# A change to a kernel

A Trainium2 kernel in raw Bass. Each change is traced through the code before it is run; then its result is given, and at the end why.

## The inputs

The reference program's inputs, by name, type and shape:

~~~text
x: float32 [4, 1024, 512]
cond_1024: float32 [4, 512]
mask_BxS_bf1: bool [4, 1024]
L0_cond_torus_dist: float32 [1, 1024, 1024]
L0_cond_ln1_g: float32 [512]
L0_cond_ln1_b: float32 [512]
L0_cond_Wqkv: float32 [512, 1536]
L0_cond_Wout: float32 [512, 512]
L0_cond_torus_scale: float32 [16]
L0_cond_ln2_g: float32 [512]
L0_cond_ln2_b: float32 [512]
L0_cond_W1: float32 [512, 2048]
L0_cond_b1: float32 [2048]
L0_cond_W2: float32 [2048, 512]
L0_cond_b2: float32 [512]
L0_cond_Wt: float32 [512, 1024]
L0_cond_bt: float32 [1024]
L1_cond_g1: float32 [512]
L1_cond_w_ada1: float32 [1024, 512]
L1_cond_b_ada1: float32 [1024]
L1_cond_w_qkv: float32 [1536, 512]
L1_cond_b_qkv: float32 [1536]
L1_cond_w_proj: float32 [512, 512]
L1_cond_b_proj: float32 [512]
L1_cond_g2: float32 [512]
L1_cond_w_ada2: float32 [1024, 512]
L1_cond_b_ada2: float32 [1024]
L1_cond_w_fc1: float32 [2048, 512]
L1_cond_b_fc1: float32 [2048]
L1_cond_w_fc2: float32 [512, 2048]
L1_cond_b_fc2: float32 [512]
~~~

## The kernel

This version passes the check below. Parts that the changes do not touch are left out, as marked.

~~~python
from contextlib import ExitStack
import concourse.bass as bass
from concourse import mybir
F32, F32R, BF16, U8 = mybir.dt.float32, mybir.dt.float32r, mybir.dt.bfloat16, mybir.dt.uint8
ACT, ALU, AX = mybir.ActivationFunctionType, mybir.AluOpType, mybir.AxisListType
P = 128
B, L, D, H, F = 4, 1024, 512, 16, 2048
HD = D // H
T = B * L
DC, FC, LT = D // P, F // P, L // P
BLK = 512
NBLK, TPB = T // BLK, BLK // P
NT = T // P
INV_SQRT_HD = float(HD) ** -0.5
LN_EPS, RMS_EPS, Q_EPS = 1e-5, 1e-6, 1e-5
ROUND = 12582912.0
# ... lines 17 to 20 left out
    def up(self, by=1):
        self.n += by
        return self.h, by
class Engine:
    def __init__(self, e, own):
        self.e, self.own, self.seen = e, own, {}
    def wait_ge(self, sem, value):
        value += sem.base
        if value > self.seen.get(sem, 0):
            self.e.wait_ge(sem.h, value)
            self.seen[sem] = value
    def settle(self):
        self.wait_ge(self.own, self.own.n - self.own.base)
class Ring:
    def __init__(self, bufs):
        self.bufs, self.n, self.freed, self.at = bufs, 0, [()] * len(bufs), {}
    def take(self, eng, key, *freed):
        k = self.n % len(self.bufs)
        self.n += 1
        for sem, value in self.freed[k]:
            eng.wait_ge(sem, value)
        self.freed[k] = freed
        self.at[key] = self.bufs[k]
        return self.bufs[k]
class Loads:
    def __init__(self, bufs, sems):
        self.bufs, self.sems, self.n, self.freed, self.at = bufs, sems, 0, [()] * len(bufs), {}
    def take(self, eng, key, n_dma, *freed):
        k = self.n % len(self.bufs)
        self.n += 1
        for sem, value in self.freed[k]:
            eng.wait_ge(sem, value)
        self.freed[k] = freed
        self.at[key] = self.bufs[k], self.sems[k], self.sems[k].n - self.sems[k].base + 16 * n_dma
        return self.bufs[k], self.sems[k]
    def ready(self, eng, key):
        buf, sem, value = self.at[key]
        eng.wait_ge(sem, value)
        return buf
# ... lines 60 to 62 left out
    def room(self, eng, i):
        k, before = i % len(self.bufs), i // len(self.bufs)
        eng.wait_ge(self.sems[k], 16 * self.n_dma * before)
        return self.bufs[k]
    def of(self, i):
        k = i % len(self.bufs)
        return self.bufs[k], self.sems[k]
    def done(self, eng):
        for sem in self.sems:
            eng.wait_ge(sem, sem.n - sem.base)
# ... lines 73 to 77 left out
        self.sp = Engine(nc.sync, self.new_sem())
# ... lines 79 to 83 left out
        self.K, self.nc, self.name, self.sems, self.n = K, K.nc, name, [], 0
# ... lines 85 to 92 left out
    def sem(self):
        s = self.K.spare.pop(0) if self.K.spare else self.K.new_sem()
        s.base = s.n
        self.sems.append(s)
        return s
    def sb(self, name, shape, dt=F32):
        return self.ctx.enter_context(self.nc.sbuf_tensor(f"{name}", shape, dt))
    def ps(self, name, shape, dt=F32):
        return self.ctx.enter_context(self.nc.psum_tensor(f"{name}", shape, dt))
    def ring(self, name, n, shape, dt=F32):
        return Ring([self.sb(f"{name}{i}", shape, dt) for i in range(n)])
    def ps_ring(self, name, n, shape, dt=F32):
        return Ring([self.ps(f"{name}{i}", shape, dt) for i in range(n)])
    def loads(self, name, n, shape, dt=F32):
        return Loads([self.sb(f"{name}{i}", shape, dt) for i in range(n)], [self.sem() for _ in range(n)])
    def stores(self, name, n, shape, dt=F32, n_dma=1):
        return Stores([self.sb(f"{name}{i}", shape, dt) for i in range(n)], [self.sem() for _ in range(n)], n_dma)
# ... lines 110 to 113 left out
    nc, a, pe, dve, act, pool, sp = K.nc, K.a, K.pe, K.dve, K.act, K.pool, K.sp
# ... lines 115 to 119 left out
        hi = [S.sb(f"hThi{i}", [P, DC, BLK], F32R) for i in range(2)]
        lo = [S.sb(f"hTlo{i}", [P, DC, BLK], F32R) for i in range(2)]
# ... lines 122 to 124 left out
        qst = S.stores("qstage", 4, [P, 2, BLK], F32R, 2)
        vst = S.stores("vstage", 2, [P, D])
        ps_r = S.ps_ring("pA", 7, [P, BLK])
# ... lines 128 to 133 left out
        s_var, s_pow, s_x, s_turned, s_hT, s_hi, s_lo = (S.sem() for _ in range(7))
        s_mm, s_qhi, s_qlo, s_v = (S.sem() for _ in range(4))
        x_rows = a["x"].rearrange("b l d -> (b l) d")
        N_CONST = 7
        def load_x(i):
            x, s = xs.take(sp, i, 1, (s_turned, DC * (i + 1)))
            nc.sync.dma_start(x[:], x_rows[i * BLK:(i + 1) * BLK, :].rearrange("(t p) d -> p t d", p=P)).then_inc(*s.up(16))
# ... lines 141 to 169 left out
        def turn(i):
            x = xs.at[i][0]
            pe.wait_ge(s_x, i + 1)
            for c in range(DC):
                ps = ps_r.take(pe, ("turned", i, c), (s_hT, DC * i + c + 1))
                for t in range(TPB):
                    op = nc.tensor.transpose(ps[:, t * P:(t + 1) * P], x[:, t, c * P:(c + 1) * P], K.ident[:])
                op.then_inc(*s_turned.up())
# ... lines 178 to 266 left out
        def low_half(i):
            dve.wait_ge(s_hi, i + 1)
            if i >= 2:
                dve.wait_ge(s_mm, (2 * DC + TPB) * (i - 1))
            nc.vector.tensor_tensor(lo[i % 2][:], hT[:], hi[i % 2][:], ALU.subtract).then_inc(*s_lo.up())
# ... lines 272 to 323 left out
PAIR, GRP = 2, 4
QW = L // 4
HALF = LT // 2
# ... lines 327 to 330 left out
    nc, a, pe, dve, act, pool, sp = K.nc, K.a, K.pe, K.dve, K.act, K.pool, K.sp
    bias = lay == 0
# ... lines 333 to 341 left out
        pT = [S.sb(f"PT{n_}{i}", [P, LT, L]) for i in range(2)]
# ... lines 343 to 347 left out
        pt_r = S.ps_ring(f"pt{n_}", 3, [P, HALF, P])
# ... lines 349 to 430 left out
        def turn(s):
            sn = sn_b[s % 5]
            pe.wait_ge(s_exp, s + 1)
            for g in range(2):
                ps = pt_r.take(pe, ("turn", s, g), copied(s, g))
                for i in range(HALF):
                    op = nc.tensor.transpose(ps[:, i, :], sn[:, (g * HALF + i) * P:(g * HALF + i + 1) * P], K.ident[:])
                op.then_inc(*s_turn.up())
# ... lines 439 to 541 left out
def rstd_start(K, v, var, scale, eps, s_var):
    K.nc.vector.tensor_scalar(v, var, scale, eps, ALU.mult, ALU.add).then_inc(*s_var.up())
def rstd_pow(K, r, v, s_pow):
    K.nc.gpsimd.tensor_tensor(r, v, K.mhalf[:, 0:1], ALU.pow).then_inc(*s_pow.up())
def rstd_end(K, v, r, t):
    nc, dve = K.nc, K.dve
    nc.vector.tensor_scalar(t, r, r, v, ALU.mult, ALU.mult).then_inc(*dve.own.up())
    dve.settle()
    nc.vector.tensor_scalar(t, t, -0.5, 1.5, ALU.mult, ALU.add).then_inc(*dve.own.up())
    dve.settle()
    nc.vector.tensor_tensor(r, r, t, ALU.mult).then_inc(*dve.own.up())
    dve.settle()
SRC = {"qkv": "w_qkvT", "proj": "w_projT", "fc1": "w_fc1T", "fc2": "w_fc2T", "ada1": "w_ada1T", "ada2": "w_ada2T"}
SHAPE = {"qkv": (D, 3 * D), "proj": (D, D), "fc1": (D, F), "fc2": (F, D), "ada1": (D, 2 * D), "ada2": (D, 2 * D)}
# ... lines 556 to 558 left out
    rows, cols = SHAPE[n]
# ... lines 560 to 565 left out
    nc, a, pe, dve, act, pool, sp = K.nc, K.a, K.pe, K.dve, K.act, K.pool, K.sp
    outer = ExitStack()
    with outer:
        sb = lambda name, shape, dt=F32: outer.enter_context(nc.sbuf_tensor(name, shape, dt))
# ... lines 570 to 574 left out
def stage_outproj(K, w1h, w1l, w2h, w2l, raw_b):
    nc, a, pe, dve, act, pool, sp = K.nc, K.a, K.pe, K.dve, K.act, K.pool, K.sp
    with Stage(K, "C") as S:
# ... lines 578 to 580 left out
        o_l, x_l = S.loads("oC", 3, [P, D]), S.loads("xC", 4, [P, D])
# ... lines 582 to 585 left out
        st = [S.sb(f"statC{i}", [P, 12]) for i in range(4)]
        hT = [S.sb(f"hTC{i}", [P, DC, P]) for i in range(2)]
        hi, lo = S.stores("hChi", 3, [P, DC, P], F32R), S.stores("hClo", 3, [P, DC, P], F32R)
# ... lines 589 to 591 left out
        s_To, s_oh, s_ol, s_mm, s_x, s_var, s_pow, s_xh, s_Tx, s_hT, s_hi, s_lo, s_xb = (S.sem() for _ in range(13))
# ... lines 593 to 597 left out
        def load_w(j):
            src, _, _, kc, n = pieces_w[j]
            buf, s = raw.take(sp, j, 1, (s_wlo, j + 1))
            nc.sync.dma_start(buf[:].rearrange("p (c n) -> p c n", n=n), src.rearrange("(c p) n -> p c n", p=P)).then_inc(*s.up(16))
        def split_hi(j):
            _, hi_w, _, _, n = pieces_w[j]
            buf = raw.ready(act, j)
            nc.scalar.activation(hi_w, buf[:].rearrange("p (c n) -> p c n", n=n), ACT.Copy).then_inc(*s_whi.up())
        def split_lo(j):
            _, hi_w, lo_w, _, n = pieces_w[j]
            dve.wait_ge(s_whi, j + 1)
            nc.vector.tensor_tensor(lo_w, raw.at[j][0][:].rearrange("p (c n) -> p c n", n=n), hi_w, ALU.subtract).then_inc(*s_wlo.up())
        def load_tile(i):
            rows = slice(i * P, (i + 1) * P)
# ... lines 612 to 615 left out
        def sync_program():
# ... lines 617 to 622 left out
            for s in range(NT + 4):
# ... lines 624 to 632 left out
                if 0 <= s - 4 < NT:
                    i = s - 4
                    rows = slice(i * P, (i + 1) * P)
# ... lines 636 to 641 left out
        def tensor_program():
            for s in range(NT + 4):
                if s < NT:
                    ps, o = po_r.take(pe, s, (s_ol, s + 1)), o_l.ready(pe, s)
# ... lines 646 to 648 left out
                if 0 <= s - 1 < NT:
                    i = s - 1
                    ps = pm_r.take(pe, i, (s_x, i + 1))
# ... lines 652 to 657 left out
                if 0 <= s - 3 < NT:
                    i = s - 3
                    ps = px_r.take(pe, i, (s_hT, i + 1))
# ... lines 661 to 664 left out
        def scalar_program():
            split_hi(0)
            split_hi(1)
            for s in range(NT + 4):
# ... lines 669 to 675 left out
                if 0 <= s - 3 < NT:
# ... lines 677 to 681 left out
                    for c in range(DC):
                        op = nc.scalar.activation(hT[i % 2][:, c, :], px_r.at[i][:, c * P:(c + 1) * P], ACT.Identity,
                                                  bias=b2[:, c:c + 1], scale=g2[:, c:c + 1])
                    op.then_inc(*s_hT.up())
        def vector_program():
# ... lines 687 to 721 left out
        def gpsimd_program():
# ... lines 723 to 740 left out
def stage_fc0(K, w1h, w1l, w2h, w2l, raw_b):
    nc, a, pe, dve, act, pool, sp = K.nc, K.a, K.pe, K.dve, K.act, K.pool, K.sp
    LAG = 2
    with Stage(K, "M") as S:
# ... lines 745 to 752 left out
        x_l = S.loads("xM", 4, [P, D])
# ... lines 754 to 764 left out
        s_asum, s_tot, s_totr, s_tern, s_raw, s_cn, s_cT, s_cq, s_ada, s_emb, s_embr = (S.sem() for _ in range(11))
# ... lines 766 to 772 left out
        at = {}
        n_raw = n_tern = 0
        for kind, i, n, c, piece in work:
# ... lines 776 to 782 left out
        def load_h2(i):
            cols = slice(i * BLK, (i + 1) * BLK)
# ... lines 785 to 787 left out
        def sync_work(kind, i, n, c, piece):
# ... lines 789 to 799 left out
            rows, cols, wide = piece
# ... lines 801 to 805 left out
        def sync_store(kind, i, n, c, piece):
            if kind != "tern" or n.startswith("ada"):
                return
            rows, cols, wide = piece
# ... lines 810 to 814 left out
        def sync_program():
# ... lines 816 to 821 left out
            for u in range(N_STEP):
# ... lines 823 to 832 left out
                if f == 4:
                    for t in range(TPB):
                        rows = slice(i * BLK + t * P, i * BLK + (t + 1) * P)
# ... lines 836 to 844 left out
        def store_x2(i):
            for t in range(TPB):
                rows = slice(i * BLK + t * P, i * BLK + (t + 1) * P)
# ... lines 848 to 853 left out
        def fc1(u):
            i, f = divmod(u, FC)
            h, l = hi_l.ready(pe, i), lo_l.ready(pe, i)
            ps = pf_r.take(pe, u, (s_gf, u + 1))
# ... lines 858 to 903 left out
        def scalar_program():
            act.wait_ge(s_b1, 16)
            for u in range(N_STEP):
# ... lines 907 to 914 left out
                nc.scalar.activation(gh[u % 3][:], gf[u % 2][:], ACT.Copy).then_inc(*s_gh.up())
        def vector_work(kind, i, n, c, piece):
            q = [m for _, m in TERN_ORDER].index(n)
            if kind == "sum":
                buf = raw.ready(dve, (kind, n, c))
                if c == 0 and q:
                    dve.wait_ge(s_tot, q)
                nc.vector.tensor_reduce(asum[:, c:c + 1], buf[:], AX.X, ALU.add, apply_absolute_value=True).then_inc(*s_asum.up())
                dve.wait_ge(s_asum, s_asum.n - s_asum.base)
                nc.vector.engine_nop().then_inc(*s_raw.up())
            elif kind == "mean":
                rows, cols = SHAPE[n]
                w = K.wmean[:, i:i + 1]
                dve.wait_ge(s_tot, q + 1)
                nc.vector.tensor_reduce(w, misc[:, 0:len(pieces(n))], AX.X, ALU.add).then_inc(*s_totr.up())
                dve.wait_ge(s_totr, q + 1)
                nc.vector.tensor_scalar(w, w, 1.0 / (rows * cols), Q_EPS, ALU.mult, ALU.max).then_inc(*dve.own.up())
                dve.settle()
                nc.vector.reciprocal(wsc[:], w).then_inc(*dve.own.up())
                dve.settle()
            elif kind == "tern":
                buf, k = raw.ready(dve, (kind, n, c)), at["store", n, c]
                nc.vector.tensor_scalar(buf[:], buf[:], wsc[:], ROUND, ALU.mult, ALU.add).then_inc(*dve.own.up())
                dve.settle()
                nc.vector.tensor_scalar(buf[:], buf[:], ROUND, 1.0, ALU.subtract, ALU.min).then_inc(*dve.own.up())
                dve.settle()
# ... lines 941 to 946 left out
                nc.vector.tensor_scalar(tern.of(k)[0][:], buf[:], -1.0, None, ALU.max).then_inc(*s_tern.up())
                dve.wait_ge(s_tern, k + 1)
                nc.vector.engine_nop().then_inc(*s_raw.up())
            else:
# ... lines 951 to 953 left out
                for r in half_rows:
                    nc.vector.tensor_scalar(ct2[r, j:j + 1], cm2[r, :], K.wmean[r, i:i + 1], 1.0 / 127.0, ALU.mult, ALU.mult).then_inc(*dve.own.up())
                dve.settle()
                for half, r in enumerate(half_rows):
                    nc.vector.scalar_tensor_tensor(cn2[r, :], misc[r, :], ct2[r, j:j + 1], cn2[r, :],
                                                   ALU.mult, ALU.add).then_inc(*s_embr.up())
                    dve.wait_ge(s_embr, 2 * j + half + 1)
                    nc.vector.tensor_scalar(cn2[r, :], cn2[r, :], 1.0 if half == 0 else 0.0, None, ALU.add).then_inc(*s_emb.up())
        tern_of = {k: (n, c) for (kind, n, c), k in at.items() if kind == "store"}
# ... lines 963 to 966 left out
            dve.wait_ge(sem, 16 * before)
        def vector_program():
            dve.wait_ge(s_cond, 32)
            for r in half_rows:
                nc.vector.tensor_reduce(cm2[r, :], cn2[r, :], AX.X, ALU.max, apply_absolute_value=True).then_inc(*dve.own.up())
            dve.settle()
            for r in half_rows:
                nc.vector.tensor_scalar(cm2[r, :], cm2[r, :], Q_EPS, None, ALU.max).then_inc(*dve.own.up())
            dve.settle()
            nc.vector.reciprocal(cs[:], cm).then_inc(*dve.own.up())
            dve.settle()
            nc.vector.tensor_scalar(cs[:], cs[:], 127.0, None, ALU.mult).then_inc(*dve.own.up())
            dve.settle()
            nc.vector.tensor_scalar(cn, cn, cs[:, 0:1], ROUND, ALU.mult, ALU.add).then_inc(*dve.own.up())
            dve.settle()
            nc.vector.tensor_scalar(cn, cn, ROUND, 127.0, ALU.subtract, ALU.min).then_inc(*s_cn.up())
            dve.wait_ge(s_cT, 1)
            nc.vector.tensor_copy(cqT[:], misc[:, 0:DC * B].rearrange("p (c b) -> p c b", b=B)).then_inc(*s_cq.up())
            for u in range(N_STEP + LAG):
                if u < N_STEP:
                    dve.wait_ge(s_gh, u + 1)
                    if u >= 3:
                        dve.wait_ge(s_f2, TPB * (u - 2))
                    nc.vector.tensor_tensor(gl[u % 3][:], gf[u % 2][:], gh[u % 3][:], ALU.subtract).then_inc(*s_gl.up())
                i, f = divmod(u - LAG, FC)
                if u >= LAG and f == FC - 1:
                    for t in range(TPB):
                        x = x_l.ready(dve, (i, t))
                        dve.wait_ge(s_f2, TPB * (u - LAG) + t + 1)
                        nc.vector.tensor_tensor(x[:], pacc[t][:], x[:], ALU.add).then_inc(*s_x2.up())
                    dve.wait_ge(s_bpb, 16)
                    for t in range(TPB):
                        k = TPB * i + t
                        dve.wait_ge(s_x2, k + 1)
                        if k:
                            dve.wait_ge(s_xbst, 16 * k)
                        nc.vector.tensor_tensor(xb2[:], x_l.at[i, t][0][:], bpb[:], ALU.add).then_inc(*s_xb.up())
                if u < len(work):
                    vector_work(*work[u])
        sync_program()
# ... lines 1007 to 1012 stand in the diff
    nc.sync.dma_start(gg[:], K.a[f"L1_cond_g{i}"].partition_broadcast(P)).then_inc(*s_g.up(16))
    def load(b):
        nc.sync.dma_start(G[:, b, :], K.emb_s[i][b, 0, :].partition_broadcast(P)).then_inc(*s_b[b].up(16))
        nc.sync.dma_start(Sh[:, b, :], K.emb_s[i][b, 1, :].partition_broadcast(P)).then_inc(*s_b[b].up(16))
    def ready(b, s_G):
        K.pool.wait_ge(s_g, 16)
        K.pool.wait_ge(s_b[b], 32)
        nc.gpsimd.tensor_tensor(G[:, b, :], G[:, b, :], gg[:], ALU.mult).then_inc(*s_G.up())
    return G, Sh, load, ready
def step_of(K, src, step, sc, s_step):
    nc, dve = K.nc, K.dve
    nc.vector.tensor_reduce(step, src, AX.X, ALU.max, apply_absolute_value=True).then_inc(*dve.own.up())
    dve.settle()
    nc.vector.tensor_scalar(step, step, Q_EPS, 1.0 / 127.0, ALU.max, ALU.mult).then_inc(*dve.own.up())
    dve.settle()
    nc.vector.reciprocal(sc, step).then_inc(*s_step.up())
# ... lines 1029 to 1227 stand in the diff
    with Stage(K, "F") as S:
        wp, w1, w2 = S.sb("wtproj", [P, DC, D], BF16), S.sb("wtfc1", [P, DC, F], BF16), S.sb("wtfc2", [P, FC, D], BF16)
        brow, braw, blow = S.sb("browF", [3, F], F32R), S.sb("brawF", [3, F]), S.sb("blowF", [3, F], F32R)
        bf2, winv = S.sb("bf2", [P, D]), S.sb("winv", [P, 1])
        o_l, x_l = S.loads("oF", 3, [P, D]), S.loads("xF", 4, [P, D])
        x3 = [S.sb(f"x3F{i}", [P, D]) for i in range(4)]
        xo = S.stores("xoF", 8, [P, D])
        jo, jx = [S.sb(f"joF{i}", [P, D]) for i in range(2)], [S.sb(f"jxF{i}", [P, D]) for i in range(2)]
        junk = S.sb("sqF", [P, D])
        xn = [S.sb(f"xnF{i}", [P, D]) for i in range(3)]
        oq, xq = [S.sb(f"oqF{i}", [P, D], BF16) for i in range(2)], [S.sb(f"xqF{i}", [P, D], BF16) for i in range(2)]
        oT, xT = [S.sb(f"oTF{i}", [P, DC, P], BF16) for i in range(2)], [S.sb(f"xTF{i}", [P, DC, P], BF16) for i in range(2)]
        rc, rT = [S.sb(f"rcF{i}", [P, 3], F32R) for i in range(2)], [S.sb(f"rTF{i}", [3, P], F32R) for i in range(2)]
        sm = [S.sb(f"smF{i}", [P, 16]) for i in range(12)]
        h = [S.sb(f"hF{i}", [P, F]) for i in range(3)]
        hq = [S.sb(f"hqF{i}", [P, F], BF16) for i in range(2)]
        hT = [S.sb(f"hTF{i}", [P, FC, P], BF16) for i in range(2)]
        pw = [S.ps(f"pwF{i}", [P, 2 * D]) for i in range(2)]
        px, ph = S.ps("pxF", [P, 2 * D], BF16), S.ps("phF", [P, 2 * D], BF16)
        pp, p2 = S.ps("ppF", [P, D]), S.ps("p2F", [P, D])
        s_wp, s_w1, s_b1, s_w2, s_g, s_brow, s_blow, s_row, s_bf2 = (S.sem() for _ in range(9))
        s_ada = [S.sem() for _ in range(B)]
        s_so, s_jo, s_oq, s_To, s_oT, s_pp, s_x3, s_sq, s_rs, s_xb, s_G = (S.sem() for _ in range(11))
        s_xg, s_sx, s_jx, s_rc, s_xq, s_Tx, s_xT, s_f1, s_ga, s_gb = (S.sem() for _ in range(10))
        s_sh, s_jh, s_hq, s_Th, s_hT, s_f2, s_y = (S.sem() for _ in range(7))
        out_rows = K.out.rearrange("b l d -> (b l) d")
        TAIL = 7
        def col(i, c):
            return sm[i % 12][:, c:c + 1]
        def load_tile(i):
            rows = slice(i * P, (i + 1) * P)
            o, s = o_l.take(sp, i, 1, (s_jo, i + 1))
            nc.sync.dma_start(o[:], K.o_s[rows, :]).then_inc(*s.up(16))
            x, s = x_l.take(sp, i, 1, (s_x3, i + 1))
            nc.sync.dma_start(x[:], K.x2b_s[rows, :]).then_inc(*s.up(16))
        load_tile(0)
        nc.sync.dma_start(wp[:], K.tern_s["proj"].rearrange("(c p) n -> p c n", p=P)).then_inc(*s_wp.up(16))
        G, Sh, load_b, ready_b = load_ada(K, S, 2, s_g, s_ada)
        def sync_program():
            load_b(0)
            load_tile(1)
            nc.sync.dma_start(braw[:], a["L1_cond_b_fc1"].partition_broadcast(3)).then_inc(*s_b1.up(16))
            nc.sync.dma_start(w1[:], K.tern_s["fc1"].rearrange("(c p) n -> p c n", p=P)).then_inc(*s_w1.up(16))
            load_tile(2)
            nc.sync.dma_start(bf2[:], a["L1_cond_b_fc2"].partition_broadcast(P)).then_inc(*s_bf2.up(16))
            sp.wait_ge(s_blow, 1)
            nc.sync.dma_start(brow[1:2, :].bitcast(F32), blow[1:2, :].bitcast(F32)).then_inc(*s_row.up(16))
# ... lines 1275 to 1277 left out
            for s in range(NT + TAIL):
                if s + 3 < NT:
                    load_tile(s + 3)
                if 0 <= s - 6 < NT:
                    i = s - 6
                    buf, sem = xo.of(i)
                    sp.wait_ge(s_y, i + 1)
                    nc.sync.dma_start(out_rows[i * P:(i + 1) * P, :], buf[:]).then_inc(*sem.up(16))
            xo.done(sp)
        def turn_o(i):
# ... lines 1288 to 1290 left out
            if i >= 2:
                pe.wait_ge(s_xT, i - 1)
            for c in range(DC):
                op = nc.tensor.transpose(px[:, c * P:(c + 1) * P], oq[i % 2][:, c * P:(c + 1) * P], K.identb[:])
            op.then_inc(*s_To.up())
        def project(i):
            pe.wait_ge(s_wp, 16)
            pe.wait_ge(s_oT, i + 1)
            if i >= 1:
                pe.wait_ge(s_x3, i)
            for d in range(DC):
                op = nc.tensor.matmul(pp[:], oT[i % 2][:, d, :], wp[:, d, :], start=d == 0, stop=d == DC - 1)
            op.then_inc(*s_pp.up())
        def turn_x(i):
            pe.wait_ge(s_xq, i + 1)
            pe.wait_ge(s_rc, i + 1)
            pe.wait_ge(s_oT, min(i + 2, NT))
            if i >= 1:
                pe.wait_ge(s_xT, i)
            for c in range(DC):
                nc.tensor.transpose(px[:, c * P:(c + 1) * P], xq[i % 2][:, c * P:(c + 1) * P], K.identb[:])
            nc.tensor.transpose(px[0:3, D:D + 2 * P].bitcast(F32), rc[i % 2][:].bitcast(F32), K.ident[:]).then_inc(*s_Tx.up())
        def fc1(i, n):
            pe.wait_ge(s_w1, 16)
            pe.wait_ge(s_row, 16)
            pe.wait_ge(s_xT, i + 1)
            if i >= 1:
                pe.wait_ge((s_ga, s_gb)[n], i)
            for g in range(2):
                cols = slice((2 * n + g) * D, (2 * n + g + 1) * D)
                for d in range(DC):
                    nc.tensor.matmul(pw[n][:, g * D:(g + 1) * D], xT[i % 2][:, d, :], w1[:, d, cols], start=d == 0, stop=False)
# ... lines 1323 to 1369 left out
        def square(i):
            act.wait_ge(s_x3, i + 1)
            act.wait_ge(s_sq, i)
            nc.scalar.activation(junk[:], x3[i % 4][:], ACT.Square, accum_out=col(i, 3)).then_inc(*s_sq.up())
        def round_x(i):
            act.wait_ge(s_sx, i + 1)
            if i >= 2:
                act.wait_ge(s_xq, i - 1)
            nc.scalar.activation(jx[i % 2][:], xn[i % 3][:], ACT.Identity, scale=col(i, 8), bias=K.round[:]).then_inc(*s_jx.up())
        def copy_xT(i):
            act.wait_ge(s_Tx, i + 1)
            if i >= 2:
                act.wait_ge(s_f1, 2 * (i - 1))
            nc.scalar.activation(rT[i % 2][:], px[0:3, D:D + 2 * P].bitcast(F32), ACT.Copy)
            nc.scalar.activation(xT[i % 2][:], px[:, 0:D].rearrange("p (c q) -> p c q", q=P), ACT.Copy).then_inc(*s_xT.up())
# ... lines 1385 to 1420 left out
        def largest(src, dst):
            nc.vector.tensor_reduce(dst, src, AX.X, ALU.max, apply_absolute_value=True).then_inc(*dve.own.up())
        def step(i, c):
            dve.settle()
            nc.vector.tensor_scalar(col(i, c), col(i, c), Q_EPS, 1.0 / 127.0, ALU.max, ALU.mult).then_inc(*dve.own.up())
            dve.settle()
            return nc.vector.reciprocal(col(i, c + 1), col(i, c))
        def scale(i, dst, src, m):
# ... lines 1429 to 1434 left out
        def quantise(dst, src):
            return nc.vector.tensor_scalar(dst[:], src[:], ROUND, 127.0, ALU.subtract, ALU.min)
# ... lines 1437 to 1444 left out
        def times_g(i):
            b = i * P // L
            dve.wait_ge(s_G, b + 1)
            dve.wait_ge(s_x3, i + 1)
            if i >= 3:
                dve.wait_ge(s_jx, i - 2)
            nc.vector.tensor_tensor(xn[i % 3][:], x3[i % 4][:], G[:, b, :], ALU.mult).then_inc(*s_xg.up())
        def normalise(i):
            dve.wait_ge(s_rs, i + 1)
            dve.wait_ge(s_xg, i + 1)
            nc.vector.scalar_tensor_tensor(xn[i % 3][:], xn[i % 3][:], col(i, 5), Sh[:, i * P // L, :], ALU.mult, ALU.add).then_inc(*dve.own.up())
# ... lines 1456 to 1476 left out
        def vector_program():
# ... lines 1478 to 1526 left out
        def inverse_root(i):
# ... lines 1528 to 1538 left out
        def gpsimd_program():
            for i in range(NT):
                if i % LT == 0:
                    ready_b(i // LT, s_G)
                inverse_root(i)
                pool.wait_ge(s_bf2, 16)
                pool.wait_ge(s_x3, i + 1)
                buf = xo.room(pool, i)
                nc.gpsimd.tensor_tensor(buf[:], x3[i % 4][:], bf2[:], ALU.add).then_inc(*s_xb.up())
# ... lines 1548 to 1555 left out
        K = Kernel(nc, top, a, out)
        def scratch(name, shape, dt=F32):
            return nc.dram_tensor(name, shape, dt, kind="Internal").ap()
        K.qk_s = {(w, p): scratch(f"s_{w}{p}", (D, T)) for w in "qk" for p in ("hi", "lo")}
        K.v_s, K.o_s = scratch("s_v", (T, D)), scratch("s_o", (T, D))
        K.x1_s, K.x2_s, K.x2b_s = (scratch("s_" + n, (T, D)) for n in ("x1", "x2", "x2b"))
        K.h2_s = {p: scratch(f"s_h2{p}", (D, T)) for p in ("hi", "lo")}
        K.tern_s = {n: scratch("s_t" + n, SHAPE[n], BF16) for n in ("qkv", "proj", "fc1", "fc2")}
        K.emb_s = {i: scratch(f"s_emb{i}", (B, 2, D)) for i in (1, 2)}
        sb = lambda name, shape, dt=F32: top.enter_context(nc.sbuf_tensor(name, shape, dt))
        K.ident, K.identb, K.ones = sb("ident", [P, P]), sb("identb", [P, P], BF16), sb("ones", [P, P])
        K.G0, K.B0, K.ascale = sb("G0", [P, DC, B]), sb("B0", [P, DC, B]), sb("ascale", [P, H])
        K.cpad, K.mhalf = sb("cpad", [B, L], F32R), sb("mhalf", [P, TPB])
        K.round, K.wmean = sb("round", [P, 1]), sb("wmean", [P, 6])
# ... lines 1570 to 1596 left out
~~~

## The check

Each version is built for the chip and then run in the instruction-level simulator with its race detector on. The run must end, and the outputs must be finite and agree with the reference within bounds. A version can fail by a data race, a semaphore race, a deadlock, NaN or inf, wrong values, a read of memory that it has not written, or a refusal by the build. The simulator fills memory that was never written with NaN and refuses most reads of bytes that still belong to an earlier tile.

## Change 1, to the kernel above

~~~diff
--- before.py
+++ after.py
@@ -1007,6 +1007,39 @@
         tensor_program()
         scalar_program()
         vector_program()
+PIECES = ((0, 0), (0, 1), (0, 2), (1, 0), (1, 1), (2, 0))
+def bias_rows(K, S, name, n, s_raw, s_split, s_row):
+    nc, dve, sp = K.nc, K.dve, K.sp
+    rows, rest = S.sb("brow" + name, [6, n], BF16), S.sb("brest" + name, [6, n])
+    second, third = S.sb("bp2" + name, [6, n], BF16), S.sb("bp3" + name, [6, n], BF16)
+    def load(src):
+        nc.sync.dma_start(rest[:], src.partition_broadcast(6)).then_inc(*s_raw.up(16))
+    def split():
+        dve.wait_ge(s_raw, 16)
+        nc.vector.tensor_copy(rows[:], rest[:]).then_inc(*dve.own.up())
+        dve.settle()
+        nc.vector.tensor_tensor(rest[:], rest[:], rows[:], ALU.subtract).then_inc(*dve.own.up())
+        dve.settle()
+        nc.vector.tensor_copy(second[:], rest[:]).then_inc(*dve.own.up())
+        dve.settle()
+        nc.vector.tensor_tensor(third[:], rest[:], second[:], ALU.subtract).then_inc(*s_split.up())
+    def place():
+        sp.wait_ge(s_split, 1)
+        for row, (_, piece) in enumerate(PIECES):
+            if piece:
+                nc.sync.dma_start(rows[row:row + 1, :], (None, second, third)[piece][row:row + 1, :]).then_inc(*s_row.up(16))
+    return rows, load, split, place
+def inverse_pieces(K, rc, left, sc, winv, s_rc):
+    nc, pool = K.nc, K.pool
+    nc.gpsimd.tensor_scalar(left, sc, winv, 1.0, ALU.mult, ALU.mult).then_inc(*pool.own.up())
+    pool.settle()
+    nc.gpsimd.tensor_copy(rc[:, 0:3], left.to_broadcast([P, 3])).then_inc(*pool.own.up())
+    pool.settle()
+    nc.gpsimd.tensor_tensor(left, left, rc[:, 0:1], ALU.subtract).then_inc(*pool.own.up())
+    pool.settle()
+    nc.gpsimd.tensor_copy(rc[:, 3:5], left.to_broadcast([P, 2])).then_inc(*pool.own.up())
+    pool.settle()
+    nc.gpsimd.tensor_tensor(rc[:, 5:6], left, rc[:, 3:4], ALU.subtract).then_inc(*s_rc.up())
 def load_ada(K, S, i, s_g, s_b):
     nc, sp = K.nc, K.sp
     G, Sh, gg = S.sb(f"Gada{i}", [P, B, D]), S.sb(f"Sada{i}", [P, B, D]), S.sb(f"gada{i}", [P, D])
@@ -1029,199 +1062,223 @@
 def stage_qkv1(K):
     nc, a, pe, dve, act, pool, sp = K.nc, K.a, K.pe, K.dve, K.act, K.pool, K.sp
     with Stage(K, "D") as S:
-        wq = S.sb("wtqkv", [P, DC, 3 * D], BF16)
-        bT, bqT, bvb = S.sb("bqkT", [P, 2 * DC]), S.sb("bqT", [P, DC]), S.sb("bvb", [P, D])
-        x_l = S.loads("xD", 6, [P, D])
-        xn, jk = [S.sb(f"xnD{i}", [P, D]) for i in range(4)], [S.sb(f"jkD{i}", [P, D]) for i in range(3)]
+        wq, winv = S.sb("wtqkv", [P, DC, 3 * D], BF16), S.sb("winvD", [P, 1])
+        x_l = S.loads("xD", 8, [P, D])
+        xn, jx = [S.sb(f"xnD{i}", [P, D]) for i in range(4)], [S.sb(f"jxD{i}", [P, D]) for i in range(2)]
         junk = S.sb("sqD", [P, D])
-        xq = [S.sb(f"xqD{i}", [P, D], BF16) for i in range(3)]
-        sm = [S.sb(f"smD{i}", [P, 8]) for i in range(8)]
-        dg = [S.sb(f"dgD{i}", [P, P]) for i in range(3)]
-        xT = [S.sb(f"xTD{i}", [P, DC, BLK], BF16) for i in range(3)]
-        tb = [S.sb(f"TbD{i}", [P, 2, BLK]) for i in range(2)]
-        dq = [S.sb(f"dqD{i}", [P, TPB]) for i in range(3)]
-        tm = [S.sb(f"tmD{i}", [P, BLK]) for i in range(3)]
-        qst, vst = S.stores("qstageD", 4, [P, 2, BLK], F32R, 2), S.stores("vstageD", 2, [P, D])
-        ps_r, pt_r, pb = S.ps_ring("pD", 4, [P, BLK]), S.ps_ring("ptD", 2, [P, DC * P], BF16), [S.ps(f"pbD{i}", [P, BLK]) for i in range(2)]
-        s_w, s_b, s_g, s_sq, s_var, s_pow, s_xn, s_xm, s_step, s_jk, s_xq, s_dq, s_dg = (S.sem() for _ in range(13))
-        s_T, s_xT, s_bc, s_tb, s_mm, s_tm, s_qhi, s_qlo, s_v, s_G, s_bq = (S.sem() for _ in range(11))
+        xq = [S.sb(f"xqD{i}", [P, D], BF16) for i in range(2)]
+        xT = [S.sb(f"xTD{i}", [P, DC, P], BF16) for i in range(2)]
+        rc, rT = [S.sb(f"rcD{i}", [P, 6], BF16) for i in range(2)], [S.sb(f"rTD{i}", [6, P], BF16) for i in range(2)]
+        sm = [S.sb(f"smD{i}", [P, 16]) for i in range(16)]
+        row = {w: [S.sb(f"{w}rowD{i}", [P, D]) for i in range(2)] for w in "qk"}
+        st = {w: S.stores(w + "stD", 2, [P, 2, DC, BLK], F32R, 2) for w in "qk"}
+        vst = S.stores("vstD", 4, [P, D])
+        px = S.ps("pxD", [P, 2 * D], BF16)
+        pr, pT = {w: S.ps(f"p{w}D", [P, D]) for w in "qkv"}, {w: S.ps(f"pT{w}D", [P, DC, P]) for w in "qk"}
+        s_w, s_g, s_braw, s_split, s_row, s_winv, s_G = (S.sem() for _ in range(7))
         s_ada = [S.sem() for _ in range(B)]
-        N_GRP = 2 * DC + TPB
-        TAIL = 9
+        s_sq, s_rs, s_xg, s_xn, s_sx, s_jx, s_dq, s_rc, s_xq, s_Tx, s_xT, s_v = (S.sem() for _ in range(12))
+        s_m, s_e, s_T, s_hi, s_lo = ({w: S.sem() for w in "qkv"} for _ in range(5))
+        TAIL = 8
+        factor = {"q": -INV_SQRT_HD, "k": 1.0}
+        brow, load_bias, split_bias, place_bias = bias_rows(K, S, "D", 3 * D, s_braw, s_split, s_row)
+        def col(i, c):
+            return sm[i % 16][:, c:c + 1]
         def load_x(i):
-            x, s = x_l.take(sp, i, 1, (s_xn, i + 1))
+            x, s = x_l.take(sp, i, 1, (s_xg, i + 1))
             nc.sync.dma_start(x[:], K.x2_s[i * P:(i + 1) * P, :]).then_inc(*s.up(16))
-        nc.sync.dma_start(bT[:], a["L1_cond_b_qkv_cols"][:, 0:2 * DC]).then_inc(*s_b.up(16))
-        nc.sync.dma_start(bvb[:], a["L1_cond_b_qkv"][2 * D:3 * D].partition_broadcast(P)).then_inc(*s_b.up(16))
+        load_x(0)
         G, Sh, load_b, ready_b = load_ada(K, S, 1, s_g, s_ada)
-        def groups(s):
-            i, q = divmod(s - 7, TPB)
-            return [(i, j) for j in range(3 * q, 3 * q + 3)] if 0 <= i < NBLK else []
         def sync_program():
-            load_x(0)
             load_b(0)
+            load_bias(a["L1_cond_b_qkv"])
             for i in range(1, 4):
                 load_x(i)
             nc.sync.dma_start(wq[:], K.tern_s["qkv"].rearrange("(c p) n -> p c n", p=P)).then_inc(*s_w.up(16))
+            place_bias()
             for b in range(1, B):
                 load_b(b)
             for s in range(NT + TAIL):
                 if s + 4 < NT:
                     load_x(s + 4)
-                for i, j in groups(s - 1):
-                    if j < 2 * DC:
-                        w, c = "qk"[j // DC], j % DC
-                        buf, sem = qst.of(2 * DC * i + j)
-                        sp.wait_ge(s_qlo, 2 * DC * i + j + 1)
-                        for n, part in enumerate(("hi", "lo")):
-                            nc.sync.dma_start(K.qk_s[w, part][c * P:(c + 1) * P, i * BLK:(i + 1) * BLK],
-                                              buf[:, n, :].bitcast(F32)).then_inc(*sem.up(16))
-                    else:
-                        t = j - 2 * DC
-                        buf, sem = vst.of(TPB * i + t)
-                        sp.wait_ge(s_v, TPB * i + t + 1)
-                        nc.sync.dma_start(K.v_s[i * BLK + t * P:i * BLK + (t + 1) * P, :], buf[:]).then_inc(*sem.up(16))
-            qst.done(sp)
-            vst.done(sp)
-        def turn(i):
-            blk, t = divmod(i, TPB)
-            ps = pt_r.take(pe, i, (s_xT, i + 1))
+                i = s - 4
+                if 0 <= i < NT:
+                    buf, sem = vst.of(i)
+                    sp.wait_ge(s_v, i + 1)
+                    nc.sync.dma_start(K.v_s[i * P:(i + 1) * P, :], buf[:]).then_inc(*sem.up(16))
+                    if i % TPB == TPB - 1:
+                        cols = slice(i // TPB * BLK, (i // TPB + 1) * BLK)
+                        for w in "qk":
+                            buf, sem = st[w].of(i // TPB)
+                            sp.wait_ge(s_lo[w], i + 1)
+                            for n, part in enumerate(("hi", "lo")):
+                                nc.sync.dma_start(K.qk_s[w, part][:, cols].rearrange("(c p) t -> p c t", p=P),
+                                                  buf[:, n].bitcast(F32)).then_inc(*sem.up(16))
+            for r in (vst, st["q"], st["k"]):
+                r.done(sp)
+        def turn_x(i):
             pe.wait_ge(s_xq, i + 1)
+            pe.wait_ge(s_rc, i + 1)
+            if i >= 1:
+                pe.wait_ge(s_xT, i)
             for c in range(DC):
-                op = nc.tensor.transpose(ps[:, c * P:(c + 1) * P], xq[i % 3][:, c * P:(c + 1) * P], K.identb[:])
-            op.then_inc(*s_T.up())
-            pe.wait_ge(s_dg, i + 1)
-            if t == 0 and blk >= 2:
-                pe.wait_ge(s_tb, 2 * (blk - 1))
-            nc.tensor.matmul(pb[blk % 2][:, t * P:(t + 1) * P], K.ones[:], dg[i % 3][:], start=True, stop=True).then_inc(*s_bc.up())
+                nc.tensor.transpose(px[:, c * P:(c + 1) * P], xq[i % 2][:, c * P:(c + 1) * P], K.identb[:])
+            nc.tensor.transpose(px[0:6, D:D + P], rc[i % 2][:], K.identb[:]).then_inc(*s_Tx.up())
+        def project(i, w):
+            pe.wait_ge(s_xT, i + 1)
+            if i >= 1:
+                pe.wait_ge(s_v if w == "v" else s_e[w], i)
+            cols = slice("qkv".index(w) * D, ("qkv".index(w) + 1) * D)
+            for d in range(DC):
+                nc.tensor.matmul(pr[w][:], xT[i % 2][:, d, :], wq[:, d, cols], start=d == 0, stop=False)
+            nc.tensor.matmul(pr[w][:], rT[i % 2][:], brow[:, cols], start=False, stop=True).then_inc(*s_m[w].up())
+        def turn_row(i, w):
+            pe.wait_ge(s_e[w], i + 1)
+            if i >= 1:
+                pe.wait_ge(s_lo[w], i)
+            for c in range(DC):
+                op = nc.tensor.transpose(pT[w][:, c, :], row[w][i % 2][:, c * P:(c + 1) * P], K.ident[:])
+            op.then_inc(*s_T[w].up())
         def tensor_program():
             pe.wait_ge(s_w, 16)
+            pe.wait_ge(s_row, 48)
             for s in range(NT + TAIL):
-                for i, j in groups(s):
-                    x = xT[i % 3]
-                    pe.wait_ge(s_xT, TPB * (i + 1))
-                    if j < 2 * DC:
-                        ps = ps_r.take(pe, (i, j), (s_tm, 2 * DC * i + j + 1))
-                        for d in range(DC):
-                            op = nc.tensor.matmul(ps[:], wq[:, d, j * P:(j + 1) * P], x[:, d, :], start=d == 0, stop=d == DC - 1)
-                    else:
-                        t = j - 2 * DC
-                        ps = ps_r.take(pe, (i, j), (s_v, TPB * i + t + 1))
-                        for d in range(DC):
-                            op = nc.tensor.matmul(ps[:], x[:, d, t * P:(t + 1) * P], wq[:, d, 2 * D:3 * D], start=d == 0, stop=d == DC - 1)
-                    op.then_inc(*s_mm.up())
-                if 0 <= s - 3 < NT:
-                    turn(s - 3)
+                if 0 <= s - 1 < NT:
+                    project(s - 1, "k")
+                    project(s - 1, "v")
+                if s < NT:
+                    turn_x(s)
+                if 0 <= s - 1 < NT:
+                    turn_row(s - 1, "q")
+                    turn_row(s - 1, "k")
+                if s < NT:
+                    project(s, "q")
+        def square(i):
+            x = x_l.ready(act, i)
+            if i >= 16:
+                act.wait_ge(s_v, i - 15)
+            act.wait_ge(s_sq, i)
+            nc.scalar.activation(junk[:], x[:], ACT.Square, accum_out=col(i, 3)).then_inc(*s_sq.up())
+        def round_x(i):
+            act.wait_ge(s_sx, i + 1)
+            if i >= 2:
+                act.wait_ge(s_xq, i - 1)
+            nc.scalar.activation(jx[i % 2][:], xn[i % 4][:], ACT.Identity, scale=col(i, 8), bias=K.round[:]).then_inc(*s_jx.up())
+        def copy_xT(i):
+            act.wait_ge(s_Tx, i + 1)
+            if i >= 2:
+                act.wait_ge(s_m["v"], i - 1)
+            nc.scalar.activation(rT[i % 2][:], px[0:6, D:D + P], ACT.Copy)
+            nc.scalar.activation(xT[i % 2][:], px[:, 0:D].rearrange("p (c q) -> p c q", q=P), ACT.Copy).then_inc(*s_xT.up())
+        def scale_row(i, w):
+            act.wait_ge(s_dq, i + 1)
+            act.wait_ge(s_m[w], i + 1)
+            if i >= 2:
+                act.wait_ge(s_T[w], i - 1)
+            nc.scalar.activation(row[w][i % 2][:], pr[w][:], ACT.Copy, scale=col(i, 9)).then_inc(*s_e[w].up())
+        def high_half(i, w):
+            buf, t = st[w].room(act, i // TPB), i % TPB
+            act.wait_ge(s_T[w], i + 1)
+            nc.scalar.activation(buf[:, 0, :, t * P:(t + 1) * P], pT[w][:], ACT.Copy, scale=factor[w]).then_inc(*s_hi[w].up())
         def scalar_program():
             for s in range(NT + TAIL):
+                if 0 <= s - 5 < NT:
+                    copy_xT(s - 5)
+                if 0 <= s - 6 < NT:
+                    high_half(s - 6, "q")
+                if 0 <= s - 4 < NT:
+                    round_x(s - 4)
+                if 0 <= s - 6 < NT:
+                    high_half(s - 6, "k")
                 if s < NT:
-                    x = x_l.ready(act, s)
-                    if s >= 8:
-                        act.wait_ge(s_dq, s - 7)
-                    act.wait_ge(s_sq, s)
-                    nc.scalar.activation(junk[:], x[:], ACT.Square, accum_out=sm[s % 8][:, 0:1]).then_inc(*s_sq.up())
+                    square(s)
+                if 0 <= s - 5 < NT:
+                    scale_row(s - 5, "q")
+                    scale_row(s - 5, "k")
+        def times_g(i):
+            b = i * P // L
+            x = x_l.ready(dve, i)
+            dve.wait_ge(s_G, b + 1)
+            if i >= 4:
+                dve.wait_ge(s_jx, i - 3)
+            nc.vector.tensor_tensor(xn[i % 4][:], x[:], G[:, b, :], ALU.mult).then_inc(*s_xg.up())
+        def normalise(i):
+            dve.wait_ge(s_rs, i + 1)
+            dve.wait_ge(s_xg, i + 1)
+            nc.vector.scalar_tensor_tensor(xn[i % 4][:], xn[i % 4][:], col(i, 5), Sh[:, i * P // L, :], ALU.mult, ALU.add).then_inc(*s_xn.up())
+        def quantise(i):
+            dve.wait_ge(s_jx, i + 1)
+            if i >= 2:
+                dve.wait_ge(s_Tx, i - 1)
+            nc.vector.tensor_scalar(xq[i % 2][:], jx[i % 2][:], ROUND, 127.0, ALU.subtract, ALU.min).then_inc(*s_xq.up())
+        def low_half(i, w):
+            buf, t = st[w].of(i // TPB)[0], i % TPB
+            dve.wait_ge(s_hi[w], i + 1)
+            nc.vector.scalar_tensor_tensor(buf[:, 1, :, t * P:(t + 1) * P], pT[w][:], factor[w], buf[:, 0, :, t * P:(t + 1) * P],
+                                           ALU.mult, ALU.subtract).then_inc(*s_lo[w].up())
+        def largest(i):
+            dve.wait_ge(s_xn, i + 1)
+            nc.vector.tensor_reduce(col(i, 7), xn[i % 4][:], AX.X, ALU.max, apply_absolute_value=True).then_inc(*dve.own.up())
+        def scale_v(i):
+            buf = vst.room(dve, i)
+            dve.wait_ge(s_dq, i + 1)
+            dve.wait_ge(s_m["v"], i + 1)
+            nc.vector.tensor_scalar(buf[:], pr["v"][:], col(i, 9), 1.0, ALU.mult, ALU.mult).then_inc(*s_v.up())
+        def step(i):
+            dve.settle()
+            nc.vector.tensor_scalar(col(i, 7), col(i, 7), Q_EPS, 1.0 / 127.0, ALU.max, ALU.mult).then_inc(*dve.own.up())
+            dve.settle()
+            nc.vector.reciprocal(col(i, 8), col(i, 7)).then_inc(*s_sx.up())
+        def vector_program():
+            nc.vector.reciprocal(winv[:], K.wmean[:, 0:1]).then_inc(*s_winv.up())
+            for s in range(NT + TAIL):
+                if s < NT:
+                    times_g(s)
+                if 0 <= s - 1 < NT:
+                    normalise(s - 1)
+                if 0 <= s - 2 < NT:
+                    quantise(s - 2)
+                if 0 <= s - 4 < NT:
+                    low_half(s - 4, "q")
+                    low_half(s - 4, "k")
+                if 0 <= s - 1 < NT:
+                    largest(s - 1)
+                if 0 <= s - 3 < NT:
+                    scale_v(s - 3)
+                if 0 <= s - 1 < NT:
+                    step(s - 1)
+                if s == 0:
+                    split_bias()
+        def inverse_root(i):
+            v, r, t = col(i, 4), col(i, 5), col(i, 6)
+            pool.wait_ge(s_sq, i + 1)
+            nc.gpsimd.tensor_scalar(v, col(i, 3), 1.0 / D, RMS_EPS, ALU.mult, ALU.add).then_inc(*pool.own.up())
+            pool.settle()
+            nc.gpsimd.tensor_tensor(r, v, K.mhalf[:, 0:1], ALU.pow).then_inc(*pool.own.up())
+            pool.settle()
+            nc.gpsimd.tensor_scalar(t, r, r, v, ALU.mult, ALU.mult).then_inc(*pool.own.up())
+            pool.settle()
+            nc.gpsimd.tensor_scalar(t, t, -0.5, 1.5, ALU.mult, ALU.add).then_inc(*pool.own.up())
+            pool.settle()
+            nc.gpsimd.tensor_tensor(r, r, t, ALU.mult).then_inc(*s_rs.up())
+        def gpsimd_program():
+            pool.wait_ge(s_winv, 1)
+            for s in range(NT + TAIL):
                 if 0 <= s - 2 < NT:
                     i = s - 2
-                    act.wait_ge(s_step, i + 1)
-                    if i >= 3:
-                        act.wait_ge(s_xq, i - 2)
-                    nc.scalar.activation(jk[i % 3][:], xn[i % 4][:], ACT.Identity, scale=sm[i % 8][:, 5:6], bias=K.round[:]).then_inc(*s_jk.up())
-                for i, j in groups(s):
-                    if j >= 2 * DC:
-                        continue
-                    if j == 0:
-                        act.wait_ge(s_bc, TPB * (i + 1))
-                        if i >= 2:
-                            act.wait_ge(s_tm, 2 * DC * (i - 1))
-                        nc.scalar.activation(tb[i % 2][:, 0, :], pb[i % 2][:], ACT.Copy, scale=-INV_SQRT_HD).then_inc(*s_tb.up())
-                        nc.scalar.activation(tb[i % 2][:, 1, :], pb[i % 2][:], ACT.Copy).then_inc(*s_tb.up())
-                    u = 2 * DC * i + j
-                    act.wait_ge(s_bq, 1)
-                    sg = qst.room(act, u)
-                    act.wait_ge(s_tm, u + 1)
-                    bcol = bqT[:, j:j + 1] if j < DC else bT[:, j:j + 1]
-                    nc.scalar.activation(sg[:, 0, :], tm[u % 3][:], ACT.Identity, bias=bcol).then_inc(*s_qhi.up())
-                if 0 <= s - 3 < NT:
-                    i = s - 3
-                    blk, t = divmod(i, TPB)
-                    act.wait_ge(s_T, i + 1)
-                    if blk >= 3:
-                        act.wait_ge(s_mm, N_GRP * (blk - 2))
-                    nc.scalar.activation(xT[blk % 3][:, :, t * P:(t + 1) * P], pt_r.at[i][:].rearrange("p (c q) -> p c q", q=P),
-                                         ACT.Copy).then_inc(*s_xT.up())
-        def vector_program():
-            dve.wait_ge(s_b, 32)
-            nc.vector.tensor_scalar(bqT[:], bT[:, 0:DC], -INV_SQRT_HD, None, ALU.mult).then_inc(*s_bq.up())
-            for s in range(NT + TAIL):
+                    pool.wait_ge(s_sx, i + 1)
+                    nc.gpsimd.tensor_scalar(col(i, 9), col(i, 7), K.wmean[:, 0:1], 1.0, ALU.mult, ALU.mult).then_inc(*s_dq.up())
+                    if i >= 2:
+                        pool.wait_ge(s_Tx, i - 1)
+                    inverse_pieces(K, rc[i % 2], col(i, 10), col(i, 8), winv[:], s_rc)
                 if s < NT:
-                    dve.wait_ge(s_sq, s + 1)
-                    rstd_start(K, sm[s % 8][:, 1:2], sm[s % 8][:, 0:1], 1.0 / D, RMS_EPS, s_var)
-                if 0 <= s - 1 < NT:
-                    i = s - 1
-                    b, t = i * P // L, sm[i % 8]
-                    dve.wait_ge(s_pow, i + 1)
-                    rstd_end(K, t[:, 1:2], t[:, 2:3], t[:, 3:4])
-                    dve.wait_ge(s_G, b + 1)
-                    if i >= 4:
-                        dve.wait_ge(s_jk, i - 3)
-                    nc.vector.scalar_tensor_tensor(xn[i % 4][:], x_l.at[i][0][:], t[:, 2:3], G[:, b, :], ALU.mult, ALU.mult).then_inc(*s_xn.up())
-                if 0 <= s - 2 < NT:
-                    i = s - 2
-                    dve.wait_ge(s_xm, i + 1)
-                    step_of(K, xn[i % 4][:], sm[i % 8][:, 4:5], sm[i % 8][:, 5:6], s_step)
-                for i, j in groups(s):
-                    if j < 2 * DC:
-                        u = 2 * DC * i + j
-                        dve.wait_ge(s_tb, 2 * i + 1 + j // DC)
-                        dve.wait_ge(s_mm, N_GRP * i + j + 1)
-                        if u >= 3:
-                            dve.wait_ge(s_qlo, u - 2)
-                        nc.vector.tensor_tensor(tm[u % 3][:], ps_r.at[i, j][:], tb[i % 2][:, j // DC, :], ALU.mult).then_inc(*s_tm.up())
-                    else:
-                        t = j - 2 * DC
-                        buf = vst.room(dve, TPB * i + t)
-                        dve.wait_ge(s_mm, N_GRP * i + j + 1)
-                        nc.vector.scalar_tensor_tensor(buf[:], ps_r.at[i, j][:], dq[i % 3][:, t:t + 1], bvb[:], ALU.mult, ALU.add).then_inc(*s_v.up())
-                for i, j in groups(s):
-                    if j < 2 * DC:
-                        u = 2 * DC * i + j
-                        sg = qst.of(u)[0]
-                        bcol = bqT[:, j:j + 1] if j < DC else bT[:, j:j + 1]
-                        dve.wait_ge(s_qhi, u + 1)
-                        nc.vector.scalar_tensor_tensor(sg[:, 1, :], tm[u % 3][:], bcol, sg[:, 0, :], ALU.add, ALU.subtract).then_inc(*s_qlo.up())
-                if 0 <= s - 3 < NT:
-                    i = s - 3
-                    blk, t = divmod(i, TPB)
-                    dve.wait_ge(s_jk, i + 1)
-                    if i >= 3:
-                        dve.wait_ge(s_T, i - 2)
-                    nc.vector.tensor_scalar(xq[i % 3][:], jk[i % 3][:], ROUND, 127.0, ALU.subtract, ALU.min).then_inc(*s_xq.up())
-                    if t == 0 and blk >= 3:
-                        dve.wait_ge(s_v, TPB * (blk - 2))
-                    nc.vector.tensor_scalar(dq[blk % 3][:, t:t + 1], sm[i % 8][:, 4:5], K.wmean[:, 0:1], 1.0, ALU.mult, ALU.mult).then_inc(*s_dq.up())
-        def gpsimd_program():
-            for s in range(NT + TAIL):
-                if s < NT and s % LT == 0:
-                    ready_b(s // LT, s_G)
-                if s < NT:
-                    pool.wait_ge(s_var, s + 1)
-                    rstd_pow(K, sm[s % 8][:, 2:3], sm[s % 8][:, 1:2], s_pow)
-                if 0 <= s - 1 < NT:
-                    i = s - 1
-                    b = i * P // L
-                    pool.wait_ge(s_xn, i + 1)
-                    nc.gpsimd.tensor_tensor(xn[i % 4][:], xn[i % 4][:], Sh[:, b, :], ALU.add).then_inc(*s_xm.up())
-                if 0 <= s - 3 < NT:
-                    i = s - 3
-                    blk, t = divmod(i, TPB)
-                    pool.wait_ge(s_dq, i + 1)
-                    if i >= 3:
-                        pool.wait_ge(s_bc, i - 2)
-                    nc.gpsimd.tensor_scalar(dg[i % 3][:], K.ident[:], dq[blk % 3][:, t:t + 1], 1.0, ALU.mult, ALU.mult).then_inc(*s_dg.up())
+                    if s % LT == 0:
+                        ready_b(s // LT, s_G)
+                    inverse_root(s)
         sync_program()
         tensor_program()
+        vector_program()
         scalar_program()
-        vector_program()
         gpsimd_program()
 def stage_mlp1(K):
     nc, a, pe, dve, act, pool, sp = K.nc, K.a, K.pe, K.dve, K.act, K.pool, K.sp
~~~

### Trace

1. Hunks in order.
- `bias_rows` is new: `rows` (BF16 [6, n]), `rest`, `second`, `third`, and semaphores `s_braw`, `s_split`, `s_row`.
- `inverse_pieces` is new: GpSimd writes `rc` [P, 6] BF16 and `left`.
- `stage_qkv1` is rewritten. `x_l` goes from 6 to 8 slots and is freed by `s_xg` where it was freed by `s_xn`. Queries and keys now come as rows, and `turn_row` transposes them.
- The PSUM tensors are `px`, three `pr` and two `pT`. The stores are `st["q"]`, `st["k"]` and `vst`. All five engine programs are new.

2. Space.
- `px` is 1024 BF16 = 2048 bytes. Each `pr` and each `pT` is 512 fp32 = 2048 bytes. That makes six banks of eight.
- The printed SBUF tensors of the stage come to about 164,400 bytes: `st` 65,536, `load_ada` 18,432, `x_l` 16,384, `bias_rows` 15,360, `wq` 12,288, the rest smaller. This is far below the roughly 208 KiB that the Trainium skill gives as usable (SBUF page).

3. Bias rows.
- `PIECES` gives piece 0 to rows 0, 3, 5, piece 1 to rows 1, 4 and piece 2 to row 2. `place` therefore issues three DMAs, and `pe.wait_ge(s_row, 48)` is their full count.
- `rc` holds inverse piece 0 in columns 0:3, piece 1 in 3:5 and piece 2 in 5, which matches the first members of the pairs.
- Could `place` overwrite `rows` while the subtract reads it? `s_split` rises on the last split op, after a `dve.settle()` over the earlier ones. Closed.
- Values: `left` is (1/step)·(1/wmean), and col 9 is step·wmean, so the bias returns at scale 1.

4. PE operands.
- `rT` and `brow` are both BF16 with K = 6 at partition 0. The `rc` transpose writes 128 two-byte elements from byte 1024 with unit step, so every pair is an aligned word.
- `px` is rewritten only after `pe.wait_ge(s_xT, i)`. The `rT` copy carries no increment, but it precedes the `xT` copy on ScalarE, whose queue is strict FIFO, and the latter raises `s_xT`.
- `pr[w]` waits for `s_e[w]` or `s_v`, and `pT[w]` waits for `s_lo[w]`, which follows `s_hi[w]`. No bank is read and written together.

5. Small rings.
- `jx` is reused after `s_xq` i-1, `xq` and `rc` after `s_Tx` i-1, `xT` and `rT` after `s_m["v"]` i-1 (v is the last projection of a tile), and `row` after `s_T`.
- `xn[i % 4]` is rewritten after `s_jx` i-3. `round_x(i-4)` waited for `s_sx`, hence for `largest(i-4)` too. Closed.
- `sm` has 16 slots. For i = 16, `square` waits `s_v` ≥ 1. `scale_row(0)` precedes it on ScalarE, and the Pool and Vector writes of slot 0 follow `s_sq` ≥ 17. Closed.

6. Stores. `st[w].room` is waited on ScalarE, and `low_half` inherits it through `s_hi[w]`. Block 0 is stored at `s = 7` after `s_lo[w]` ≥ 4, and tile 8 returns to that buffer only after 32. `vst` uses four slots with its own wait in `scale_v`. Closed.

7. Deadlock, middle trip s = 10.
- Vector `quantise(8)` needs `round_x(8)` at ScalarE trip 12. Before it come `copy_xT(7)`, which needs `xq(7)` from Vector trip 9, and `high_half(6, "q")`, which needs `turn_row(6)` and so `s_lo` of tile 5, Vector trip 9.
- `low_half(6, …)` and `scale_v(7)` on trip 10 need ScalarE trip 12 and PE trip 8. Neither needs a later Vector trip.
- Pool's `inverse_root(9)` follows `inverse_pieces(7)`, which needs `step(7)` from Vector trip 8. No cycle. The last trip, s = 39, has no load left and only drains.

8. The `x_l` ring has two readers of each slot: ScalarE through `nc.scalar.activation(junk[:], x[:], ACT.Square, …)` and Vector through `times_g`. The release is `x_l.take(sp, i, 1, (s_xg, i + 1))`, which only `times_g` raises. What orders the refill after `square`?
- Late trip s = 10: `load_x(14)` refills the slot of tile 6. SP has already passed `sp.wait_ge(s_v, 6)` on trip 9. That increment is `scale_v(5)`, Vector trip 8, which follows `normalise(7)` on that trip. `normalise(7)` waited for `s_rs` ≥ 8, and `inverse_root(7)` waited for `s_sq` ≥ 8. So `square(6)` is done, by a roundabout path.
- First reuse, s = 4: the loads before it are tile 0, tiles 1 to 3, then 4 to 7 on trips 0 to 3, all into fresh slots. `load_x(8)` takes slot 0 and waits `s_xg` ≥ 1. On trips 0 to 3, `i = s - 4` is negative, so SP has waited for no `s_v`. The `s_v` ≥ 1 wait of trip 4 stands after `load_x(8)`.

9. Does `s_xg` ≥ 1 carry `square(0)` in some other way?
- `times_g(0)` waits for the load of x and for `s_G` ≥ 1. `ready_b(0)` on Pool waits for DMA counts and, earlier, `s_winv`, which Vector raises. It stands before `inverse_root(0)`, so it carries no `s_sq`.
- SP's only other printed wait in the stage is `s_split` ≥ 1. Vector raises it on trip 0 after `times_g(0)`, again without a wait on ScalarE.
- No printed path leads from `square(0)` to the DMA of `load_x(8)`. ScalarE reads `xD0` while that DMA may write it, and the engines run independently unless a semaphore joins them (architecture page of the Trainium skill). In time, `square(0)` probably runs early, but nothing makes it.

10. Is any later reuse exposed? At s = 5, `load_x(9)` replaces tile 1 after SP saw `s_v` ≥ 1, from Vector trip 3 behind `normalise(2)`, so `square(1)` is done. Only the first reuse is open.

11. Weighing. The counts, operands, banks and the trip order hold. The one fault is the missing order between `square(0)` and the refill by `load_x(8)`. It does not disturb values on the likely schedule, but a detector that follows semaphore order has two accesses to `xD0` with none between them. The forecast is a data race on that slot. The remaining doubt is whether the detector reports a pair that lies far apart in time.

Verdict before the run: it fails with a data race (chance of passing: 27 in 100).

### Result

The version failed with a data race.

~~~text
RaceCondition: Single-core race (core 0)
WRITE(xD0) without proper synchronization with prior op READ(xD0) which is Activation instruction #1783, but this WRITE is only synchronized with Activation instructions through #1782. The current op is SDMA packets on HWDGE queue of SP (qSPDynamicHW) engines 0,1,2,3,4,5,6,7,8,9,10,11,12,13,14,15 (#905 on engine 0).
Prior Instruction I-29056 : ACT Activation wait:S[s33]>=118 out=[dt.float32@sqD_set:[[512, 128], [1, 512]], dt.float32@smD0_set+3:[[16, 128], [1, 1]]] in=[dt.float32@xD0_set:[[512, 128], [1, 512]], 0, 1, 0] func=ActivationFunctionType.Square  update:S[s33]++1
Current Instruction I-27022 :  SP DMACopy wait:S[s35]>=81 out=[dt.float32@xD0_set:[[512, 128], [1, 512]]] in=[dt.float32@s_x2_set+524288:[[512, 128], [1, 512]]] queue=qSPDynamicHW mode=Copy oob_is_err=True cce_op=AluOpType.bypass single_packet=False ant_dge_precooked=True  update:S[s6]+=16
~~~

## Trying a fix

Steps 8 and 9 found it: source offset 524288 is row 1024, hence `load_x(8)`. The DMA's `S[s35]>=81` is `s_xg`; #1783 is `square(0)` on `xD0`, raising s33, `s_sq`. The slot's release must count both readers, so `s_sq` joins it.

~~~diff
--- before.py
+++ after.py
@@ -1086,5 +1086,5 @@
             return sm[i % 16][:, c:c + 1]
         def load_x(i):
-            x, s = x_l.take(sp, i, 1, (s_xg, i + 1))
+            x, s = x_l.take(sp, i, 1, (s_xg, i + 1), (s_sq, i + 1))
             nc.sync.dma_start(x[:], K.x2_s[i * P:(i + 1) * P, :]).then_inc(*s.up(16))
         load_x(0)
~~~

`Loads.take` waits for every pair in `freed`, so `load_x(8)` now follows both `times_g(0)` and `square(0)`, and every later refill likewise. `square(i)` runs on ScalarE trip i and needs neither tile i + 8 nor a store from the blocked SP trip, so no cycle appears. No space or semaphore is added. What remains is a fault that the first race hid, perhaps in values or in a left-out line. Chance of passing: 88 in 100.

The patched version passed the check.

The pass confirms that the added `(s_sq, i + 1)` cures the race, and no second fault showed; the patched version was not run on a chip. A refill may no longer start before ScalarE has finished its read, which is the order the slot needs. By steps 8 and 10 the later refills already had it, so there the wait only makes it direct. Nothing of the change is given up.

## Why change 1 failed

The rule is the message's: a DMA's write into a slot must be synchronized with every prior read of that slot by another engine. In the passing kernel the slot was freed by `s_xn`, whose multiply used the root and so followed `dve.wait_ge(s_sq, s + 1)`. The change multiplies by G without waiting for the root, so the release no longer carries that cover. On a chip, tile 0's sum of squares could take in tile 8's data if ScalarE ran that late; not run, and likely rare.

The trace in hindsight. The forecast before the first run was right, and steps 8 and 9 decided it.

Step 9 has one false phrase: "SP's only other printed wait in the stage is `s_split` ≥ 1". SP also has `sp.wait_ge(s_lo[w], i + 1)` and the `done` waits. They all come after `load_x(8)`; the first `s_lo` wait is on trip 7, so the finding stands. Step 7 is also wrong that trip s = 39 drains: no engine has work on it, the last being `high_half(31, "k")` on ScalarE's trip 37, and SP's `done` waits stand after the loop; its finding of no cycle is not touched.

The result settles the doubt in step 11 for this pair, which was reported; the message does not show how far apart in time the two accesses were. The patched version's pass also supports the findings of steps 2 to 7 as far as the check goes, including the reliance on ScalarE's FIFO in step 4; for a chip it settles nothing. It does not test step 10, because the added wait orders the later refills in any case.

To carry over. When a change moves the operation that frees a load slot ahead of a wait it used to follow, list every engine that reads the slot and check that the refill is ordered after each read, by the release or by another chain of waits, especially at the first reuse, before later waits supply an indirect order.
